# A change to a kernel

A Trainium2 kernel in raw Bass. Each change is traced through the code before it is run; then its result is given, and at the end why.

## The inputs

The reference program's inputs, by name, type and shape:

~~~text
x: float32 [3125, 128]
src: int32 [100000]
dst: int32 [100000]
edge_type_8: int32 [100000]
edge_weight1: float32 [100000, 1]
L0_gnn_W1l: float32 [128, 128]
L0_gnn_b1: float32 [128]
L0_gnn_W1r: float32 [128, 128]
L0_gnn_W2l: float32 [128, 128]
L0_gnn_b2: float32 [128]
L0_gnn_W2r: float32 [128, 128]
L1_gnn_q_w0: float32 [128, 128]
L1_gnn_q_b0: float32 [128]
L1_gnn_k_w0: float32 [128, 128]
L1_gnn_k_b0: float32 [128]
L1_gnn_v_w0: float32 [128, 128]
L1_gnn_v_b0: float32 [128]
L1_gnn_s_w0: float32 [128, 128]
L1_gnn_s_b0: float32 [128]
L1_gnn_q_w1: float32 [128, 128]
L1_gnn_q_b1: float32 [128]
L1_gnn_k_w1: float32 [128, 128]
L1_gnn_k_b1: float32 [128]
L1_gnn_v_w1: float32 [128, 128]
L1_gnn_v_b1: float32 [128]
L1_gnn_s_w1: float32 [128, 128]
L1_gnn_s_b1: float32 [128]
L2_gnn_Wq: float32 [128, 128]
L2_gnn_bq: float32 [128]
L2_gnn_Wk: float32 [128, 128]
L2_gnn_bk: float32 [128]
L2_gnn_Wv: float32 [128, 128]
L2_gnn_bv: float32 [128]
L2_gnn_Wo: float32 [128, 128]
L2_gnn_bo: float32 [128]
L2_gnn_edge_bias: float32 [8, 8]
L2_gnn_W1: float32 [128, 128]
L2_gnn_b1: float32 [128]
L2_gnn_W2: float32 [128, 128]
L2_gnn_b2: float32 [128]
L2_gnn_g1: float32 [128]
L2_gnn_be1: float32 [128]
L2_gnn_g2: float32 [128]
L2_gnn_be2: float32 [128]
L3_gnn_W1: float32 [128, 128]
L3_gnn_b1: float32 [128]
L3_gnn_W2: float32 [128, 128]
L3_gnn_b2: float32 [128]
~~~

## The kernel

This version passes the check below. Parts that the changes do not touch are left out, as marked.

~~~python
from contextlib import ExitStack
import concourse.bass as bass
from concourse import mybir
F32 = mybir.dt.float32
BF16 = mybir.dt.bfloat16
F8 = mybir.dt.float8e4
I32 = mybir.dt.int32
U8 = mybir.dt.uint8
ALU = mybir.AluOpType
ACT = mybir.ActivationFunctionType
AX = mybir.AxisListType
P = 128
N = 3125
E = 100000
D = 128
HEADS = 8
CH = D // HEADS
TYPES = 8
NB = 25
NX = N // NB
NP = P
NODES = NP * NB
EVEN = 112
GROUP = 7
RING = 4
LOOPS = 28
# ... lines 27 to 34 left out
LO = 64
HI = NODES // LO
AW = D + 2 * HEADS
# ... lines 38 to 44 stand in the diff
PIECE = NB // PIECES
NEG = -1.0e30
SCALE = CH ** -0.5
EPS = 1e-5
# ... lines 49 to 55 stand in the diff
    "sage1": [["T_agg0"], ["lin0"], ["T_h1"]],
    "sage2": [["T_agg1"], ["lin1"], [], [], ["T_in2"], ["qkvs2"]],
    "conv1": [["T_in3"], ["qkvs3"]],
    "conv2": [[], [], ["T_in4"], ["qkv4"]],
    "graph": [["T_att4"], ["wo4"], [], [], ["T_ffn4"], ["up4"], ["down4"], [], [], []],
# ... lines 61 to 76 stand in the diff
    plan, at, done, by_vector, taken = {}, 0, [], [], {False: 0, True: 0}
    for phase, stages in PHASES.items():
        for stage, b in in_stages(phase):
# ... lines 80 to 89 left out
def gnn_kernel(nc, A):
    JOB, TAKEN, BY_VECTOR = job_plan()
    MARK = {}
    NORM = {}
    def job_end(name, b):
        first, n = JOB[name, b]
        return TAKEN[first + n - 1]
    ctx = ExitStack()
    with ctx:
        def sb(name, shape, dt=F32):
            return ctx.enter_context(nc.sbuf_tensor(name, shape, dt))
        def sem(name):
            return ctx.enter_context(nc.semaphore(name))
# ... lines 103 to 109 left out
        sorted_edges = dram("sorted_edges", [EPAD, 4], I32)
# ... lines 111 to 117 stand in the diff
        ring_plain = arena[:, 0:RING * GROUP * D].rearrange("p (s j w) -> p s j w", s=RING, j=GROUP)
        TABLE_AT = RING * GROUP * D
        parts3 = arena[0:NP, TABLE_AT:TABLE_AT + 3 * NB * D // 2].bitcast(BF16).rearrange(
            "p (a i f) -> p a i f", a=3, f=D)
        TILE_AT = TABLE_AT + 3 * NB * D // 2
        tile_no = arena[0:NP, TILE_AT:TILE_AT + NB * P // 2].bitcast(BF16).rearrange("p (i e) -> p i e", e=P)
        PICK_AT = TILE_AT + NB * P // 2
# ... lines 125 to 131 stand in the diff
        src_i = sb("src_i", [P, STEPS], I32)
# ... lines 133 to 149 left out
        zero_bf = sb("zero_bf", [P, LO], BF16)
# ... lines 151 to 158 stand in the diff
        sort_half = sb("sort_half", [P, P])
# ... lines 160 to 162 left out
        before = sb("before", [P, 1], I32)
# ... lines 164 to 187 left out
        LS = sb("LS", [P, RING, HEADS, GROUP + 1])
        DE = sb("DE", [P, 2, 2, HEADS, GROUP])
        LD = sb("LD", [P, 2, HEADS, GROUP + 1])
# ... lines 191 to 196 stand in the diff
        KN = KEEP[:, :].rearrange("p (i f) -> p i f", f=D)
        def node_rows(k):
            w = AW if KINDS[k] == ATT else D
            return last_rows[:, 0:NB * w].rearrange("p (i f) -> p i f", f=w)
# ... lines 201 to 209 left out
        MORE_AT = NB * P + STEPS + GROUP * TYPES * (1 + HEADS)
        bias_flat = bias[:, :, :].rearrange("p t h -> p (t h)")
        brow = bias_flat[0:1, NB * P:NB * P + 17 * D].rearrange("p (i f) -> p i f", f=D)
# ... lines 213 to 219 stand in the diff
        OS = [work[:, GD + (2 + b) * GS:GD + (3 + b) * GS] for b in range(2)]
        lohi = work[:, 0:2 * STEPS].rearrange("p (a t) -> p a t", a=2)
        lohi_i = work[:, 2 * STEPS:4 * STEPS].bitcast(I32).rearrange("p (a t) -> p a t", a=2)
# ... lines 223 to 230 left out
        made_at = {0: [(bias_flat, 0), (bias_flat, HOT), (work, 2 * STEPS), (work, LOW_AT + 17 * D)],
                   1: [None] * RING + [(work, MORE_AT), (work, MORE_AT + HOT)]}
        hot_made = {k: [at and at[0][0:NP, at[1]:at[1] + HOT].bitcast(BF16).rearrange("p (i e) -> p i e", e=P)
                        for at in made_at[k]] for k in made_at}
# ... lines 235 to 240 stand in the diff
        def by_edge(a):
# ... lines 242 to 244 left out
        banks_ps = ctx.enter_context(nc.psum_tensor("banks_ps", [P, 4 * 512], F32))
        bank = [banks_ps[:, b * 512:(b + 1) * 512] for b in range(4)]
        pair_ps = ctx.enter_context(nc.psum_tensor("pair_ps", [P, 2 * 512], F32))
        hist_ps, flag_ps = pair_ps[:, 0:512], pair_ps[:, 512:1024]
        iota_ps = flag_ps[:, 384:384 + LO]
        ebias_ps = flag_ps[:, 448:448 + HEADS * TYPES].rearrange("p (h k) -> p h k", k=TYPES)
        cin_ps = ctx.enter_context(nc.psum_tensor("cin_ps", [P, 512], F32))
        cout_ps = ctx.enter_context(nc.psum_tensor("cout_ps", [P, 512], F32))
        dB = [banks_ps[:, b * GS:(b + 1) * GS] for b in range(2)]
        prod = pair_ps[:, 0:GD].rearrange("p (j f) -> p j f", j=GROUP)
        next_q = pair_ps[:, GD:GS]
# ... lines 256 to 261 stand in the diff
        s_edges = sem("edges_loaded")
# ... lines 263 to 268 left out
        s_vec = sem("vec_done")
        s_pe = sem("pe_jobs")
        s_act = sem("act_jobs")
        s_evict = sem("projections_taken")
# ... lines 273 to 294 left out
        s_small = sem("pick_onehots_narrowed")
# ... lines 296 to 302 stand in the diff
        s_att = sem("att_steps")
        s_weigh = sem("weights_exped")
# ... lines 305 to 311 left out
        s_kvq = [sem(f"kvq_stored{i}") for i in range(QBUF)]
# ... lines 313 to 318 left out
        s_node = [sem(f"node_rows_landed{b}") for b in range(NBLK)]
        s_out = sem("output_stored")
        def picks(k, s):
            return PICKS[k][s] if k in PICKS else 0
# ... lines 323 to 326 left out
        def made_number(k, it, s):
            each = [len(made(k, i)) for i in range(RING)]
            return (it - 1) * sum(each) + (0 if k == 0 else RING * (LOOPS - 1)) + sum(each[:s])
        def kept(k, s):
            return [] if k == 0 else units(k, s)[:1] if k == 1 else units(k, s)
        def kept_loads(k, it, u):
            before = [j for j in PICKS if j < k and any(u == v for s in range(RING) for v, _ in kept(j, s))]
            return 16 * (len(before) * (LOOPS - 1) + it)
        def two_on(it, s):
            return (it, s + 2) if s + 2 < RING else (it + 1, s + 2 - RING)
        pick_base, picked_before = {}, 0
        for k in PICKS:
            pick_base[k] = picked_before
# ... lines 340 to 345 stand in the diff
        idx_per = {SUM: 1, MAX: 1, ATT: 4}
        agg_base, att_base, land_base, weigh_base, idx_base = {}, {}, {}, {}, {}
# ... lines 348 to 390 left out
        def att_number(k):
            return [j for j in range(PASSES) if KINDS[j] == ATT].index(k)
# ... lines 393 to 405 left out
        def _(v):
            done = [0]
            def step(ins, mark=None):
                done[0] += 1
                ins.then_inc(s_vec, 1)
                v.wait_ge(s_vec, done[0])
                if mark:
                    MARK[mark] = done[0]
# ... lines 414 to 416 left out
            def tiles(a, b):
                return a[0:NP, BLOCKS[b][0]:BLOCKS[b][1], :]
# ... lines 419 to 422 left out
            def moments(name, src, b):
                b0, b1 = BLOCKS[b]
                for i in range(b0, b1):
                    ins = v.bn_stats(bn_st[0:NP, i, :], src[0:NP, i, :])
                step(ins)
                for i in range(b0, b1):
                    ins = v.bn_aggr(mean_var[0:NP, i, :], bn_st[0:NP, i, :])
# ... lines 430 to 433 left out
            def rectified(src, dst, b):
                for i in range(*BLOCKS[b]):
                    ins = v.tensor_scalar(dst[0:NP, i, :], src[0:NP, i, :], mean_var[0:NP, i, 0:1], 0.0,
# ... lines 437 to 442 left out
            def mapped(name, src, dst, b, row, more, mark=None):
                for i in range(*BLOCKS[b]):
                    ins = v.scalar_tensor_tensor(src[0:NP, i, :], src[0:NP, i, :], mean_var[0:NP, i, 0:1],
# ... lines 446 to 448 left out
                for i in range(*BLOCKS[b]):
                    ins = v.scalar_tensor_tensor(dst[0:NP, i, :], src[0:NP, i, :], rinv[0:NP, i:i + 1], more(i),
# ... lines 451 to 498 left out
                counted(v.tensor_copy(type_i[:, :], edges_back[:, :, 2]), first + 2)
            step(v.memset(src_i[:, :], 0))
            step(v.memset(dst_i[:, :], N))
            step(v.memset(type_i[:, :], 0))
            step(v.memset(before[:, :], -1), "pads")
            for stage, b in in_stages("start"):
                if stage == 0:
                    if b == 0:
# ... lines 507 to 585 left out
            def one_hot(k, it, s, piece):
# ... lines 587 to 592 left out
                ins = v.tensor_tensor(hot_made[k][u][:, t0:t1, :],
# ... lines 594 to 602 left out
            def take_apart(k):
# ... lines 604 to 610 left out
                rest = left[k]
# ... lines 612 to 625 left out
            def edge_bias(it, s, part):
# ... lines 627 to 634 left out
                elif part == 1:
                    v.tensor_tensor(bias_k,
                                    hot_ty.unsqueeze(2).to_broadcast([P, GROUP, HEADS, TYPES]),
                                    ebias_ps.unsqueeze(1).to_broadcast([P, GROUP, HEADS, TYPES]),
                                    ALU.mult).then_inc(s_bias, 1)
                else:
                    v.tensor_reduce(bias[:, bass.ds(first, GROUP), :], bias_k, AX.X, ALU.add).then_inc(s_bias, 1)
            def part_a(k, it, s, g):
                b = s % 2
                n = 0
                def chain(ins):
                    nonlocal n
                    n += 1
                    ins.then_inc(s_att, 1)
                    v.wait_ge(s_att, after_a(k, g, n))
                first = it * (RING * GROUP) + s * GROUP
                wide = [P, GROUP, D]
                v.wait_ge(s_laid, g + (att_number(k) * GROUPS + 1))
                v.nop(nofuse=True)
# ... lines 654 to 659 stand in the diff
                if k == 4:
                    chain(v.tensor_tensor(scores, scores, bias[:, bass.ds(first, GROUP), :], ALU.add))
# ... lines 662 to 672 left out
            def part_b(k, it, s, g):
                b = s % 2
                n = 0
                def chain(ins):
                    nonlocal n
                    n += 1
                    ins.then_inc(s_att, 1)
                    v.wait_ge(s_att, after_b(k, g, n))
                v.wait_ge(s_weigh, g * 3 + (weigh_base[k] + 3))
                v.wait_ge(s_on, g + (att_number(k) * GROUPS + 1))
                chain(v.tensor_tensor_scan(flat(LS[:, s, :, :]), flat(LD[:, b, :, :]), flat(LA[b][:, :, :]),
                                           0.0, ALU.mult, ALU.add))
                vals = ring[:, s, :, D:2 * D].rearrange("p j (h c) -> p j h c", c=CH)
                wts = LA[b][:, :, 1:GROUP + 1].rearrange("p h j -> p j h").unsqueeze(3).to_broadcast(
                    [P, GROUP, HEADS, CH])
                chain(v.tensor_tensor(by_edge(msg[b]).rearrange("p j (h c) -> p j h c", c=CH), vals, wts,
                                      ALU.mult))
                if not (isinstance(g, int) and g < 2):
                    v.wait_ge(s_rows, g * 3 + (rows_base[k] - 3))
                chain(v.tensor_tensor_scan(OS[b], dB[b], msg[b], 0.0, ALU.mult, ALU.add))
                assert n == B_STEPS
            def carry_scan(k):
                v.wait_ge(s_cin, cin_count(k))
                turned = cin_ps[:, 0:3 * P].rearrange("p (a q) -> p a q", a=3)
                if KINDS[k] == SUM:
# ... lines 698 to 700 left out
                else:
# ... lines 702 to 707 left out
                    v.wait_ge(s_cexp, att_number(k) + 1)
# ... lines 709 to 761 left out
            def prepare_weights():
# ... lines 763 to 768 left out
                parts = brow3[0:1, :, :], brow_low[:, 0, :, :], brow_low[:, 1, :, :]
# ... lines 770 to 825 left out
                step(v.tensor_copy(last_i[0:NP, :], end), "last")
# ... lines 827 to 851 left out
            def projected(k, name, b, n_w):
                b0, b1 = BLOCKS[b]
                used = kvq_count(k, b) - 16 * kvq_stores(b)
                if b == 0:
# ... lines 856 to 861 stand in the diff
                    v.wait_ge(s_pe, j + 1)
                    if n_w == 4:
                        v.tensor_tensor(KN[0:NP, i, :], ps[:, 3 * D:4 * D], bias_row[0:NP, 3 * D:4 * D], ALU.add)
# ... lines 865 to 870 stand in the diff
# ... lines 871 to 878 left out
# ... lines 879 to 917 stand in the diff
                    plus(tiles(XR, b), tiles(node_rows(3), b)[:, :, 0:D], b)
                    moments("in4", XR, b)
                    rectified(XR, H, b)
                elif stage == 1:
# ... lines 922 to 928 stand in the diff
            for stage, b in in_stages("graph"):
                if stage == 0:
                    attended(4, b, f"att4_{b}")
                elif stage == 2:
                    v.wait_ge(s_act, job_end("wo4", b))
# ... lines 934 to 936 left out
                elif stage == 7:
                    v.wait_ge(s_act, job_end("down4", b))
# ... lines 939 to 961 left out
        def _(act):
# ... lines 963 to 969 left out
            def laid(name, b, dst, func=ACT.Copy):
                b0, b1 = BLOCKS[b]
                j = JOB[name, b][0]
                act.wait_ge(s_pe, j + 1)
                act.activation(dst[0:NP, b0:b1, :],
                               bank[j % 4][0:NP, 0:(b1 - b0) * D].rearrange("p (i f) -> p i f", f=D), func)\
                    .then_inc(s_act, 1)
# ... lines 977 to 980 left out
            def scale_rows(name, b):
                act.wait_ge(s_vec, MARK[f"rinv_{name}_{b}"])
                for i in range(*BLOCKS[b]):
                    ins = act.activation(H[0:NP, i, :], H[0:NP, i, :], ACT.Copy, scale=rinv[0:NP, i:i + 1])
# ... lines 985 to 997 left out
            def number_tiles(k, it, s):
                (u, j), n = made(k, s)[0], made_number(k, it, s)
                at = it * (RING * GROUP) + (s * GROUP + j)
                act.copy(pick_src[u % RING], src_i[:, at:at + 1].to_broadcast([P, NP])).then_inc(s_col, 1)
# ... lines 1002 to 1004 left out
            def narrow(k, it, s):
                (u, _), n = made(k, s)[0], made_number(k, it, s)
                act.wait_ge(s_onehot, n + 1)
                if n:
                    act.wait_ge(s_kept, 16 * n)
                act.copy(hot_small[:, :], hot_made[k][u].rearrange("p i e -> p (i e)"), saturate=False)\
                    .then_inc(s_small, 1)
            def weigh(k, s, g):
                b = s % 2
                act.wait_ge(s_att, after_a(k, g, A_STEPS[k]))
                act.activation(LD[:, b, :, 1:GROUP + 1], DE[:, b, 0, :, :], ACT.Exp).then_inc(s_weigh, 1)
                act.activation(LA[b][:, :, 1:GROUP + 1], DE[:, b, 1, :, :], ACT.Exp).then_inc(s_weigh, 1)
                act.activation(dB[b].rearrange("p (h c t) -> p h c t", h=HEADS, c=CH)[:, :, :, 1:GROUP + 1],
                               DE[:, b, 0, :, :].unsqueeze(2).to_broadcast([P, HEADS, CH, GROUP]), ACT.Exp)\
                    .then_inc(s_weigh, 1)
            def carry_on(s, to):
                act.copy(LA[to][:, :, 0], LS[:, s, :, GROUP])
                act.copy(column(msg[to], 0), column(OS[1 - to], GROUP)).then_inc(s_on, 1)
            def lay_rows(k, it, s, g):
                act.wait_ge(s_att, after_b(k, g, B_STEPS))
                if not (isinstance(it, int) and g == GROUPS - 1):
                    carry_on(s, 1 - s % 2)
                act.wait_ge(s_store[s], it * 16 + store_base(k))
                act.copy(out_att[:, s, :, 0:D], by_edge(OS[s % 2])).then_inc(s_rows, 1)
                act.copy(out_att[:, s, :, D:D + HEADS],
                         MS[:, s, :, 1:GROUP + 1].rearrange("p h j -> p j h")).then_inc(s_rows, 1)
                act.copy(out_att[:, s, :, D + HEADS:AW],
                         LS[:, s, :, 1:GROUP + 1].rearrange("p h j -> p j h")).then_inc(s_rows, 1)
            def lay_queries(k, it, s, g, far):
# ... lines 1034 to 1036 left out
                if far:
                    act.wait_ge(s_query, done * (16 * GROUP))
                    act.copy(prod, far_q).then_inc(s_laid, 1)
                else:
                    act.wait_ge(s_window[at], it * 16 + (att_number(k) * LOOPS + 1) * 16)
# ... lines 1042 to 1047 stand in the diff
                lay_queries(k, 0, 0, 0, far)
                act.wait_ge(s_vec, MARK[f"cleared{k}"])
                carry_on(RING - 1, 0)
                weigh(k, 0, 0)
                lay_queries(k, 0, 1, 1, far)
                def groups(it):
                    for s in range(RING):
                        g = it * RING + s
                        weigh(k, (s + 1) % RING, g + 1)
# ... lines 1057 to 1062 stand in the diff
                else:
                    for it in range(LOOPS - 1):
# ... lines 1065 to 1091 left out
            def carry_exps(k):
                act.wait_ge(s_vec, MARK[f"carry_in{k}"])
                act.activation(carE[:, :, :], carE[:, :, :], ACT.Exp).then_inc(s_cexp, 1)
                act.wait_ge(s_vec, MARK[f"head_in{k}"])
# ... lines 1096 to 1103 left out
            act.wait_ge(s_vec, MARK["ordered"])
            run_pass(0)
            for stage, b in in_stages("sage1"):
                if stage == 0:
                    turned("T_agg0", b, aT)
                elif stage == 1:
                    laid("lin0", b, H, ACT.Relu)
# ... lines 1111 to 1143 stand in the diff
                if stage == 0:
# ... lines 1145 to 1174 left out
        def _(pe):
# ... lines 1176 to 1179 left out
            def turn(name, b, src):
                b0, b1 = BLOCKS[b]
                ps = open_bank(JOB[name, b][0])
                for i in range(b0, b1):
                    ins = pe.transpose(ps[:, (i - b0) * NP:(i - b0 + 1) * NP], src[0:NP, i, 0:D], ident[0:NP, 0:NP])
                ins.then_inc(s_pe, 1)
            def linear(name, b, terms, b_at, xt_name, more=None):
                b0, b1 = BLOCKS[b]
                ps = open_bank(JOB[name, b][0])
                pe.wait_ge(s_act, job_end(xt_name, b))
                for i in range(b0, b1):
# ... lines 1191 to 1195 left out
                    ins = pe.matmul(acc, ones_bf[:, 0:NP], brow3[:, b_at, :], start=False, stop=True)
                ins.then_inc(s_pe, 1)
            def project(name, b, w_at, n_w, xt_name):
                b0, b1 = BLOCKS[b]
                pe.wait_ge(s_act, job_end(xt_name, b))
                for i in range(b0, b1):
                    ps = open_bank(JOB[name, b][0] + i - b0)
                    pe.matmul(ps[0:NP, 0:n_w * D], aT[:, i * NP:(i + 1) * NP], W[:, w_at:w_at + n_w, :],
                              start=True, stop=True).then_inc(s_pe, 1)
            def carry_turns(k):
# ... lines 1206 to 1210 left out
                for i in range(n):
                    src = tails[:, i, :] if KINDS[k] == ATT else out_plain[:, RING - 1, GROUP - 1, :]
                    ins = pe.transpose(cin_ps[:, i * P:(i + 1) * P], src, ident[:, :])
                ins.then_inc(s_cin, 1)
                pe.wait_ge(s_vec, MARK[f"carry{k}"])
                for i in range(n):
                    ins = pe.transpose(cout_ps[:, i * P:(i + 1) * P], tails[:, i, :], ident[:, :])
                ins.then_inc(s_cout, 1)
            def across(k, it, s):
                for u, _ in made(k, s):
                    pe.wait_ge(s_col, made_number(k, it, s) + 1)
# ... lines 1222 to 1224 left out
            def pick(k, it, s):
                for unit in units(k, s):
                    u, _ = unit
                    if unit in kept(k, s):
                        pe.wait_ge(s_back8[u], kept_loads(k, it, u))
                        hot = hot_kept[u]
                    else:
                        pe.wait_ge(s_onehot, made_number(k, it, s) + 1)
# ... lines 1233 to 1235 left out
                    for t in range(NB):
# ... lines 1237 to 1242 stand in the diff
                    for j in range(GROUP):
                        ins = pe.matmul(hist_ps[0:HI, 0:LO], hot_hi[:, s % 2, j, :], hot_lo[:, s % 2, j, :],
                                        start=False, stop=False, skip_group_check=True)
                    ins.then_inc(s_hist, 1)
            def pick_rows(k):
                last = LOOPS - 1
                pe.wait_ge(s_act, job_end({0: "T_h0", 1: "T_h1", 5: "down4", 6: "lin5"}[k], NBLK - 1))
                pe.wait_ge(s_vec, MARK[f"parts{k}"])
# ... lines 1251 to 1293 left out
            for stage, b in in_stages("sage1"):
                if stage == 0:
                    pe.wait_ge(s_vec, MARK[f"agg0_{b}"])
# ... lines 1297 to 1299 left out
                else:
                    pe.wait_ge(s_act, job_end("lin0", b))
# ... lines 1302 to 1304 left out
            for stage, b in in_stages("sage2"):
                if stage == 0:
                    pe.wait_ge(s_vec, MARK[f"agg1_{b}"])
# ... lines 1308 to 1310 left out
                elif stage == 4:
                    pe.wait_ge(s_norm, NORM["in2", b])
# ... lines 1313 to 1318 stand in the diff
                    pe.wait_ge(s_vec, MARK[f"in3_{b}"])
# ... lines 1320 to 1325 stand in the diff
                    pe.wait_ge(s_norm, NORM["in4", b])
# ... lines 1327 to 1332 stand in the diff
                    pe.wait_ge(s_vec, MARK[f"att4_{b}"])
                    turn("T_att4", b, node_rows(4))
                elif stage == 1:
                    linear("wo4", b, [(aT, wi["L2_gnn_Wo"])], bi["L2_gnn_bo"], "T_att4", H)
                elif stage == 4:
                    pe.wait_ge(s_vec, MARK[f"ffn4_{b}"])
                    turn("T_ffn4", b, T2)
                elif stage == 5:
                    b0, b1 = BLOCKS[b]
                    ps = open_bank(JOB["up4", b][0])
                    pe.wait_ge(s_act, job_end("T_ffn4", b))
# ... lines 1344 to 1349 left out
            for stage, b in in_stages("gin1"):
                if stage == 0:
                    pe.wait_ge(s_vec, MARK[f"z5_{b}"])
# ... lines 1353 to 1364 left out
        def _(sp):
# ... lines 1366 to 1384 left out
            for b, (b0, b1) in enumerate(BLOCKS):
                sp.wait_ge(s_norm, NORM["h0", b])
                sp.dma_start(block_of(table[0], b), H[0:NP, b0:b1, :]).then_inc(s_table, 16)
# ... lines 1388 to 1397 left out
                .then_inc(s_weights, 16)
# ... lines 1399 to 1404 stand in the diff
                        if KINDS[k] == ATT:
# ... lines 1406 to 1408 left out
                        sp.dma_start(dst[:, g * (GROUP * w):(g + 1) * (GROUP * w)],
# ... lines 1410 to 1416 stand in the diff
                                load_kept(k, it + 1, s)
            def keep(k, it, s):
                if made(k, s) and it not in (0, LOOPS):
                    (u, _), n = made(k, s)[0], made_number(k, it, s)
                    sp.wait_ge(s_small, n + 1)
                    sp.dma_start(kept_hots[(it - 1) * KEPT + u], hot_small[:, :]).then_inc(s_kept, 16)
            def begin_loads(k):
                if k:
                    sp.wait_ge(s_kept, 16 * (made_number(0 if k == 1 else 1, LOOPS, 0)))
                    sp.wait_ge(s_vec, MARK[f"parts{k}"])
                    for s in range(RING):
                        load_kept(k, 1, s)
            def load_kept(k, it, s):
                for i, unit in enumerate(units(k, s)):
                    if unit in kept(k, s):
                        u, _ = unit
# ... lines 1433 to 1439 stand in the diff
            def store_kvq(k, name):
                at, after = by_part(qtable[k][:, 0:D]), by_part(qtable[k][:, D:2 * D])
                for b, (b0, b1) in enumerate(BLOCKS):
# ... lines 1443 to 1445 left out
                    sp.wait_ge(s_evict, job_end(name, b))
                    sp.dma_start(block_of(table[k], b), rows3[:, :, 0:2 * D]).then_inc(done, 16)
                    sp.dma_start(at[:, b0:b1, :], queries).then_inc(done, 16)
                    if b == 0:
                        sp.dma_start(after[:, 0:b1 - 1, :], queries[:, 1:b1, :]).then_inc(done, 16)
                        for p0, p1 in ((0, EVEN), (EVEN, NP - 1)):
                            sp.dma_start(after[p0:p1, NB - 1, :], queries[1 + p0:1 + p1, 0, :]).then_inc(done, 16)
                    else:
                        sp.dma_start(after[:, b0 - 1:b1 - 1, :], queries).then_inc(done, 16)
# ... lines 1455 to 1498 left out
        def _(pool):
# ... lines 1500 to 1509 left out
            pool.affine_select(out=upper[:, :], in_=upper[:, :], compare_op=ALU.is_gt, fill=0.0, base=0,
                               pattern=[[1, HI]], channel_multiplier=-1).then_inc(s_const, 1)
# ... lines 1512 to 1514 left out
            def rows_of_group(k, s, n=GROUP):
                for j in range(n):
                    row = ring[:, s, j, :] if KINDS[k] == ATT else ring_plain[:, s, j, :]
                    fetch(row, table[k], near_idx[:, s, 0, j:j + 1], s_land[s])
# ... lines 1519 to 1521 left out
                pool.nop(nofuse=True)
# ... lines 1523 to 1529 stand in the diff
                for j in range(GROUP):
                    fetch(far_q[:, j, :], qtable[k].rearrange("n (a f) -> (n a) f", a=2),
                          near_idx[:, s, 1, j:j + 1], s_query)
            def run_pass(k):
                if KINDS[k] == ATT:
                    for b in range(NBLK - QBUF, NBLK):
                        pool.wait_ge(s_kvq[b % QBUF], kvq_count(k, b))
# ... lines 1537 to 1553 left out
                with pool.Else():
                    for it in range(LOOPS):
                        for s in range(RING):
                            staged(k, it, s)
# ... lines 1558 to 1564 stand in the diff
                    pool.wait_ge(s_vec, MARK["heads"])
# ... lines 1566 to 1568 left out
                pool.wait_ge(s_vec, MARK[f"head{k}"])
# ... lines 1570 to 1572 left out
                if k == 0:
                    pool.wait_ge(s_vec, MARK["last"])
# ... lines 1575 to 1626 left out
~~~

## The check

Each version is built for the chip and then run in the instruction-level simulator with its race detector on. The run must end, and the outputs must be finite and agree with the reference within bounds. A version can fail by a data race, a semaphore race, a deadlock, NaN or inf, wrong values, a read of memory that it has not written, or a refusal by the build. The simulator fills memory that was never written with NaN and refuses most reads of bytes that still belong to an earlier tile. The race detector takes semaphore waits and drains, with what follows from them, as order. Queue order serves between TensorE's matmuls and transposes, except in the row-tile case below; on another engine it does not order a compute instruction's write after an earlier compute instruction's read, whatever the distance. It also counts as data races, when nothing orders them, two engines on one PSUM bank and 32-partition quadrant, reads included; two matmuls from different row tiles of one tiling mode into one bank and quadrant; and two Pool instructions in which different Q7 cores both read or both write the same 16 partitions, the cores being counted from each operand's start partition. A wait on an engine's compute instruction covers its earlier compute instructions. Most reads of SBUF or PSUM bytes last written under another tensor's name are refused, padding included.

## Change 1, to the kernel above

~~~diff
--- before.py
+++ after.py
@@ -38,7 +38,7 @@
 PER_BANK = 4
 BLOCKS = [(b, min(b + PER_BANK, NB)) for b in range(0, NB, PER_BANK)]
 NBLK = len(BLOCKS)
-QBUF = 4
+QBUF = 3
 LINEAR = 6
 BIASES = 17
 PIECES = 5
@@ -49,7 +49,8 @@
 SUM, ATT, MAX = "sum", "att", "max"
 KINDS = [SUM, SUM, ATT, ATT, ATT, MAX, MAX]
 PASSES = len(KINDS)
-PICKS = {0: [1, 1, 1, 1], 1: [2, 1, 2, 1], 5: [2, 1, 2, 1], 6: [2, 1, 2, 1]}
+WIDE = [1, 1, 1, 0]
+PICKS = {0: [1, 1, 1, 1], 1: [2, 1, 2, 1], 2: WIDE, 3: WIDE, 4: WIDE, 5: [2, 1, 2, 1], 6: [2, 1, 2, 1]}
 KEPT = 6
 PHASES = {
     "start": [[], [], ["T_h0"]],
@@ -61,16 +62,16 @@
     "gin1": [["T_z5"], ["lin5"]],
     "gin2": [["T_z6"], ["lin6"], []],
 }
-def in_stages(phase):
+def in_stages(phase, after=0):
     n = len(PHASES[phase])
-    for slot in range(NBLK + n - 1):
-        for stage in reversed(range(n)):
+    for slot in range(NBLK + n - 1 + after):
+        for stage in (*reversed(range(n)), *range(n, n + after)):
             if 0 <= slot - stage < NBLK:
                 yield stage, slot - stage
-def out_last(phase):
+def out_last(phase, after=0):
     last = len(PHASES[phase]) - 1
-    for slot in range(NBLK + last):
-        for stage in (*reversed(range(last)), last):
+    for slot in range(NBLK + last + after):
+        for stage in (*reversed(range(last)), *range(last, last + 1 + after)):
             if 0 <= slot - stage < NBLK:
                 yield stage, slot - stage
 def job_plan():
@@ -111,7 +112,8 @@
         node_info = dram("node_info", [2, HI * LO])
         bias_rows = dram("bias_rows", [BIASES * D])
         kept_hots = dram("kept_hots", [(LOOPS - 1) * KEPT, P, NB * P], F8)
-        arena = sb("arena", [P, RING * GROUP * 3 * D])
+        MIDDLE_AT = NB * AW + QBUF * PER_BANK * 3 * D
+        arena = sb("arena", [P, MIDDLE_AT + NB * D])
         ring = arena[:, 0:RING * GROUP * 2 * D].rearrange("p (s j w) -> p s j w", s=RING, j=GROUP)
         window = arena[:, RING * GROUP * 2 * D:RING * GROUP * 2 * D + WINDOWS * 2 * D].rearrange(
             "p (s w) -> p s w", s=WINDOWS)
@@ -125,7 +127,8 @@
         outs = sb("outs", [P, RING * GROUP * AW])
         out_plain = outs[:, 0:RING * GROUP * D].rearrange("p (s j w) -> p s j w", s=RING, j=GROUP)
         out_att = outs[:, :].rearrange("p (s j w) -> p s j w", s=RING, j=GROUP)
-        work = sb("work", [P, 7760])
+        LOWEST_AT = GROUP * D + 4 * (GROUP + 1) * D
+        work = sb("work", [P, LOWEST_AT + NB * D])
         XR = sb("XR", [P, NB, D])
         H = sb("H", [P, NB, D])
         KEEP = sb("KEEP", [P, NB * D])
@@ -151,8 +154,10 @@
         hot_small = sb("hot_small", [P, NB * P], F8)
         near_late = sb("near_late", [P, RING, GROUP], U8)
         near_idx = sb("near_idx", [P, RING, 2, GROUP], I32)
-        hot_lo = sb("hot_lo", [P, 2, GROUP, LO], BF16)
-        hot_hi = sb("hot_hi", [P, 2, GROUP, HI], BF16)
+        hot_both = sb("hot_both", [P, NB * P], F8)
+        HI_AT, HI_END = 2 * 2 * GROUP * LO, 2 * 2 * GROUP * (LO + HI)
+        hot_lo = hot_both[:, 0:HI_AT].bitcast(BF16).rearrange("p (b j n) -> p b j n", b=2, j=GROUP)
+        hot_hi = hot_both[:, HI_AT:HI_END].bitcast(BF16).rearrange("p (b j n) -> p b j n", b=2, j=GROUP)
         late = sb("late", [P, STEPS], U8)
         unsorted_i = sb("unsorted_i", [P, 1], I32)
         slow_i = sb("slow_i", [P, 1], I32)
@@ -191,6 +196,15 @@
         last_rows = arena[0:NP, 0:NB * AW]
         kvq = arena[0:NP, NB * AW:NB * AW + QBUF * PER_BANK * 3 * D].rearrange(
             "p (s i f) -> p s i f", s=QBUF, f=3 * D)
+        W2 = 2 * D
+        kv_high = arena[0:NP, NB * AW:MIDDLE_AT].bitcast(BF16).rearrange(
+            "p (s i f two) -> p s i f two", s=QBUF, i=PER_BANK, two=2)[:, :, :, 0:W2, 1]
+        kv_rest = [outs[0:NP, u * PER_BANK * W2:(u + 1) * PER_BANK * W2].rearrange("p (i f) -> p i f", f=W2)
+                   for u in range(3)]
+        split_at = {k: [a.bitcast(BF16).rearrange("p (i f) -> p i f", f=W2) for a in (
+                        KEEP[0:NP, :] if k == 4 else H[0:NP, :, :].rearrange("p i f -> p (i f)"),
+                        arena[0:NP, MIDDLE_AT:MIDDLE_AT + NB * D], work[0:NP, LOWEST_AT:LOWEST_AT + NB * D])]
+                    for k in range(PASSES) if KINDS[k] == ATT}
         T1 = outs[:, 0:NB * D].rearrange("p (i f) -> p i f", f=D)
         aT = work[:, 0:NODES]
         T2 = work[:, NB * D:2 * NB * D].rearrange("p (i f) -> p i f", f=D)
@@ -213,7 +227,7 @@
         LOW_AT = NB * P + STEPS
         brow_low = work[0:1, LOW_AT:LOW_AT + LINEAR * D].bitcast(BF16).rearrange("p (a i f) -> p a i f", a=2, f=D)
         brow_rest = work[0:1, LOW_AT + LINEAR * D:LOW_AT + 2 * LINEAR * D].rearrange("p (i f) -> p i f", f=D)
-        bias_row = work[:, 7760 - 4 * D:7760]
+        bias_row = hot_small[:, 0:16 * D].bitcast(F32)
         GD, GS = GROUP * D, (GROUP + 1) * D
         far_q = work[:, 0:GD].rearrange("p (j f) -> p j f", j=GROUP)
         msg = [work[:, GD + b * GS:GD + (b + 1) * GS] for b in range(2)]
@@ -235,6 +249,8 @@
         KEPT_AT = NB * P // 4
         kept_flat = [work[:, u * KEPT_AT:(u + 1) * KEPT_AT].bitcast(F8) for u in range(KEPT)]
         hot_kept = [a.rearrange("p (i e) -> p i e", e=P) for a in kept_flat]
+        wide_flat = [hot_small[:, :], hot_both[:, :]]
+        hot_wide = [a.rearrange("p (i e) -> p i e", e=P) for a in wide_flat]
         pick_at = [arena[:, PICK_AT + u * (NP + P // 2):] for u in range(RING)]
         pick_src = [a[:, 0:NP] for a in pick_at]
         pick_tile = [a[0:NP, NP:NP + P // 2].bitcast(BF16) for a in pick_at]
@@ -256,6 +272,7 @@
         LA = [ps[:, 0:HEADS * (GROUP + 1)].rearrange("p (h t) -> p h t", h=HEADS) for ps in (cin_ps, cout_ps)]
         pick_bank = [b[:, 0:3 * D].rearrange("p (a f) -> p a f", a=3)
                      for b in (bank[1], bank[2], bank[3], cin_ps, cout_ps, hist_ps)]
+        wide_bank = [ps[:, 2 * D:4 * D] for ps in (cin_ps, cout_ps)]
         source_bank = [bank[0][0:NP, u * P:(u + 1) * P] for u in range(RING)]
         s_x = [sem(f"x_loaded{b}") for b in range(NBLK)]
         s_spare = sem("spare_rows_filled")
@@ -296,7 +313,8 @@
         s_kept = sem("pick_onehots_stored")
         s_back8 = [sem(f"pick_onehots_loaded{u}") for u in range(KEPT)]
         s_pick = sem("rows_picked")
-        s_whole = sem("picked_parts_summed")
+        s_whole = sem("picked_rows_whole")
+        s_split = sem("kv_parts_laid")
         s_on = sem("carried_on")
         s_store = [sem(f"rows_stored{s}") for s in range(RING)]
         s_agg = sem("agg_steps")
@@ -340,6 +358,10 @@
             picked_before += sum(PICKS[k]) * (LOOPS - 1)
         def pick_number(k, it, s):
             return (it - 1) * sum(PICKS[k]) + (pick_base[k] + sum(PICKS[k][:s]))
+        def wide_picks(k):
+            return [(it, s) for it in range(1, LOOPS) for s in range(RING) if picks(k, s)]
+        def split_count(k, b):
+            return 2 * (NBLK * att_number(k) + b)
         def landed(k, it, s):
             each = 16 * (GROUP - picks(k, s))
             return it * each + (16 * GROUP + land_base[k][s])
@@ -654,6 +676,8 @@
                 chain(v.copy_predicated(prod, near_late[:, s, :].unsqueeze(2).to_broadcast(wide),
                                         next_q.unsqueeze(1).to_broadcast(wide)))
                 v.wait_ge(s_land[s], landed(k, it, s))
+                if picks(k, s) and not (isinstance(it, int) and it == 0):
+                    v.wait_ge(s_whole, pick_number(k, it, s) + 1)
                 chain(v.tensor_tensor(prod, prod, ring[:, s, :, 0:D], ALU.mult))
                 scores = UA[:, s, 1, :, 1:GROUP + 1].rearrange("p h j -> p j h")
                 chain(v.tensor_reduce(scores, prod.rearrange("p j (h c) -> p j h c", c=CH), AX.X, ALU.add))
@@ -856,6 +880,8 @@
                     v.wait_ge(s_brow, 16 * (att_number(k) + 1))
                 if used:
                     v.wait_ge(s_kvq[b % QBUF], used)
+                if b >= QBUF:
+                    v.wait_ge(s_split, split_count(k, b - QBUF) + 1)
                 for i in range(b0, b1):
                     j = JOB[name, b][0] + i - b0
                     ps = bank[j % 4][0:NP, :]
@@ -865,6 +891,20 @@
                     v.tensor_tensor(kvq[:, b % QBUF, i - b0, :], ps[:, 0:3 * D], bias_row[0:NP, 0:3 * D],
                                     ALU.add).then_inc(s_evict, 1)
                 v.wait_ge(s_evict, job_end(name, b))
+            def take_high(k, b):
+                n = BLOCKS[b][1] - BLOCKS[b][0]
+                step(v.tensor_tensor(kv_rest[b % 3][:, 0:n, :], kvq[:, b % QBUF, 0:n, 0:W2],
+                                     kv_high[:, b % QBUF, 0:n, :], ALU.subtract), f"rest{k}_{b}")
+            def take_middle(k, b):
+                b0, b1 = BLOCKS[b]
+                v.wait_ge(s_split, split_count(k, b) + 2)
+                step(v.tensor_tensor(split_at[k][2][:, b0:b1, :], kv_rest[b % 3][:, 0:b1 - b0, :],
+                                     split_at[k][1][:, b0:b1, :], ALU.subtract),
+                     f"parts{k}" if b == NBLK - 1 else None)
+            def clear_carries(k, name):
+                v.wait_ge(s_evict, job_end(name, NBLK - 1))
+                step(v.memset(banks_ps[:, :], 0.0))
+                step(v.memset(work[:, GD:GD + 4 * GS], 0.0), f"cleared{k}")
             def plus(dst, a, b, mark=None):
                 step(v.tensor_tensor(dst, dst, a, ALU.add), mark)
             run_pass(0)
@@ -879,39 +919,48 @@
             run_pass(1)
             carry_scan(1)
             join_heads(1)
-            for stage, b in out_last("sage2"):
+            for stage, b in out_last("sage2", 2):
                 if stage == 0:
                     joined(1, b, "agg1")
                 elif stage == 5:
                     projected(2, "qkvs2", b, 4)
+                    take_high(2, b)
+                    if b == NBLK - 1:
+                        clear_carries(2, "qkvs2")
+                elif stage == 7:
+                    take_middle(2, b)
                 elif stage == 2:
                     v.wait_ge(s_act, job_end("lin1", b))
-                    plus(tiles(XR, b), tiles(T2, b), b)
+                    plus(tiles(XR, b), tiles(node_rows(1), b), b)
                     moments("in2", XR, b)
                     rectified(XR, H, b)
                 elif stage == 3:
                     inverse_root("in2", b)
-            def clear_carries(k, name):
-                v.wait_ge(s_evict, job_end(name, NBLK - 1))
-                step(v.memset(banks_ps[:, :], 0.0))
-                step(v.memset(work[:, GD:GD + 4 * GS], 0.0), f"cleared{k}")
-            clear_carries(2, "qkvs2")
             run_pass(2)
             carry_scan(2)
             join_heads(2)
-            for stage, b in out_last("conv1"):
+            for stage, b in out_last("conv1", 2):
                 if stage == 0:
                     attended(2, b)
                     plus(tiles(node_rows(2), b)[:, :, 0:D], tiles(KN, b), b, f"in3_{b}")
-                else:
+                elif stage == 1:
                     projected(3, "qkvs3", b, 4)
-            clear_carries(3, "qkvs3")
+                    take_high(3, b)
+                    if b == NBLK - 1:
+                        clear_carries(3, "qkvs3")
+                elif stage == 3:
+                    take_middle(3, b)
             run_pass(3)
             carry_scan(3)
             join_heads(3)
-            for stage, b in out_last("conv2"):
+            for stage, b in out_last("conv2", 2):
                 if stage == 3:
                     projected(4, "qkv4", b, 3)
+                    take_high(4, b)
+                    if b == NBLK - 1:
+                        clear_carries(4, "qkv4")
+                elif stage == 5:
+                    take_middle(4, b)
                 elif stage == 0:
                     attended(3, b)
                     plus(tiles(XR, b), tiles(KN, b), b)
@@ -922,7 +971,6 @@
                     inverse_root("in4", b)
             xr3 = XR[0:NP, :, :]
             step(v.tensor_tensor(xr3, xr3, affine[0:NP, 3, :].unsqueeze(1).to_broadcast([NP, NB, D]), ALU.add))
-            clear_carries(4, "qkv4")
             run_pass(4)
             carry_scan(4)
             join_heads(4)
@@ -1042,6 +1090,17 @@
                     if s % PER_WINDOW == 0:
                         act.copy(next_q, window[:, at, D:2 * D])
                     act.copy(prod, window[:, at, 0:D].unsqueeze(1).to_broadcast([P, GROUP, D])).then_inc(s_laid, 1)
+            def lay_pick(k, it, s):
+                if picks(k, s):
+                    act.wait_ge(s_pick, pick_number(k, it, s) + 1)
+                    act.copy(ring[:, s, GROUP - 1, :], wide_bank[s % 2]).then_inc(s_whole, 1)
+            def split(k, name, b):
+                (b0, b1), n = BLOCKS[b], BLOCKS[b][1] - BLOCKS[b][0]
+                high, middle, _ = split_at[k]
+                act.wait_ge(s_evict, job_end(name, b))
+                act.copy(high[:, b0:b1, :], kv_high[:, b % QBUF, 0:n, :]).then_inc(s_split, 1)
+                act.wait_ge(s_vec, MARK[f"rest{k}_{b}"])
+                act.copy(middle[:, b0:b1, :], kv_rest[b % 3][:, 0:n, :]).then_inc(s_split, 1)
             def att_pass(k, far):
                 for s in range(RING):
                     stage_group(k, 0, s, far)
@@ -1057,6 +1116,7 @@
                         lay_queries(k, it + (s + 2) // RING, (s + 2) % RING, g + 2, far)
                         lay_rows(k, it, s, g)
                         stage_group(k, it + 1, s, far)
+                        lay_pick(k, it + 1, s)
                 if far:
                     with act.Fori(0, LOOPS - 1) as it:
                         groups(it)
@@ -1111,33 +1171,39 @@
                 else:
                     turned("T_h1", b, KEEP)
             run_pass(1)
-            for stage, b in in_stages("sage2"):
+            for stage, b in in_stages("sage2", 1):
                 if stage == 0:
                     turned("T_agg1", b, aT)
                 elif stage == 1:
-                    laid("lin1", b, T2, ACT.Relu)
+                    laid("lin1", b, node_rows(1), ACT.Relu)
                 elif stage == 2:
                     take_root("in2", b)
                 elif stage == 3:
                     scale_rows("in2", b)
                 elif stage == 4:
                     turned("T_in2", b, aT)
+                elif stage == 6:
+                    split(2, "qkvs2", b)
             act.wait_ge(s_vec, MARK["windows"])
             slow = act.value_load(slow_i[0:1, 0:1], min_val=0, max_val=1)
             run_pass(2)
             carry_exps(2)
-            for stage, b in in_stages("conv1"):
+            for stage, b in in_stages("conv1", 1):
                 if stage == 0:
                     turned("T_in3", b, aT, ACT.Relu)
+                elif stage == 2:
+                    split(3, "qkvs3", b)
             run_pass(3)
             carry_exps(3)
-            for stage, b in in_stages("conv2"):
+            for stage, b in in_stages("conv2", 1):
                 if stage == 0:
                     take_root("in4", b)
                 elif stage == 1:
                     scale_rows("in4", b)
                 elif stage == 2:
                     turned("T_in4", b, aT)
+                elif stage == 4:
+                    split(4, "qkv4", b)
             run_pass(4)
             carry_exps(4)
             for stage, b in in_stages("graph"):
@@ -1237,6 +1303,19 @@
                         ins = pe.matmul(pick_bank[u], hot[:, t, :], parts3[:, :, t, :],
                                         start=(t == 0), stop=(t == NB - 1))
                     ins.then_inc(s_pick, 1)
+            def pick_wide(k):
+                last_in = {}
+                pe.wait_ge(s_vec, MARK[f"parts{k}"])
+                for n, (it, s) in enumerate(wide_picks(k)):
+                    pe.wait_ge(s_back8[s], kept_loads(k, it, s))
+                    if s % 2 in last_in:
+                        pe.wait_ge(s_whole, last_in[s % 2])
+                    last_in[s % 2] = pick_number(k, it, s) + 1
+                    for t in range(NB):
+                        for a, part in enumerate(split_at[k]):
+                            ins = pe.matmul(wide_bank[s % 2], hot_wide[n % 2][:, t, :], part[:, t, :],
+                                            start=(t == 0 and a == 0), stop=(t == NB - 1 and a == 2))
+                    ins.then_inc(s_pick, 1)
             def count_degrees(k, it, s):
                 if k == 0:
                     pe.wait_ge(s_hot, (it * RING + (s + 1)) * 2)
@@ -1313,6 +1392,7 @@
                     turn("T_in2", b, H)
                 elif stage == 5:
                     project("qkvs2", b, wi["L1_gnn_k_w0"], 4, "T_in2")
+            pick_wide(2)
             carry_turns(2)
             for stage, b in in_stages("conv1"):
                 if stage == 0:
@@ -1320,6 +1400,7 @@
                     turn("T_in3", b, node_rows(2))
                 else:
                     project("qkvs3", b, wi["L1_gnn_k_w1"], 4, "T_in3")
+            pick_wide(3)
             carry_turns(3)
             for stage, b in in_stages("conv2"):
                 if stage == 2:
@@ -1327,6 +1408,7 @@
                     turn("T_in4", b, H)
                 elif stage == 3:
                     project("qkv4", b, wi["L2_gnn_Wk"], 3, "T_in4")
+            pick_wide(4)
             carry_turns(4)
             for stage, b in in_stages("graph"):
                 if stage == 0:
@@ -1399,6 +1481,9 @@
             def store_rows(k):
                 w = AW if KINDS[k] == ATT else D
                 dst = rows[KINDS[k]].rearrange("(p t) f -> p (t f)", t=STEPS)
+                if KINDS[k] == ATT:
+                    load_wide(k, 0)
+                    load_wide(k, 1)
                 for it in range(LOOPS):
                     for s in range(RING):
                         g = it * RING + s
@@ -1410,7 +1495,11 @@
                                      slot_out(k, s).rearrange("p j f -> p (j f)")).then_inc(s_store[s], 16)
                         if k in hot_made:
                             keep(k, *two_on(it, s))
-                        if k in PICKS and it + 1 < LOOPS:
+                        if KINDS[k] == ATT:
+                            for n, (on_it, on_s) in enumerate(wide_picks(k)):
+                                if n > 1 and max(on_it * RING + on_s - 7, 0) == g:
+                                    load_wide(k, n)
+                        elif it + 1 < LOOPS:
                             if (it, s) == (0, 0):
                                 begin_loads(k)
                             elif it:
@@ -1433,7 +1522,16 @@
                         if it > 1:
                             sp.wait_ge(s_pick, pick_number(k, it - 1, s) + (i + 1))
                         sp.dma_start(kept_flat[u], kept_hots[(it - 1) * KEPT + u]).then_inc(s_back8[u], 16)
+            def load_wide(k, n):
+                it, s = wide_picks(k)[n]
+                if n > 1:
+                    sp.wait_ge(s_pick, pick_base[k] + (n - 1))
+                sp.dma_start(wide_flat[n % 2], kept_hots[(it - 1) * KEPT + s]).then_inc(s_back8[s], 16)
             def spread_biases(k):
+                if k == 2:
+                    sp.wait_ge(s_kept, 16 * made_number(1, LOOPS, 0))
+                else:
+                    sp.wait_ge(s_pick, pick_base[k])
                 first, n = bi[FIRST_BIAS[k]], 3 + (k != 4)
                 sp.dma_start(bias_row[:, 0:n * D], bias_rows[first * D:(first + n) * D].partition_broadcast(P))\
                     .then_inc(s_brow, 16)
@@ -1523,7 +1621,7 @@
             def far_group(k, it, s):
                 g = it * RING + s
                 staged(k, it, s)
-                rows_of_group(k, s)
+                rows_of_group(k, s, GROUP - (0 if isinstance(it, int) and it == 0 else picks(k, s)))
                 if not (isinstance(it, int) and g == 0):
                     pool.wait_ge(s_laid, g + att_number(k) * GROUPS)
                     pool.nop(nofuse=True)
@@ -1558,7 +1656,7 @@
                             if s % PER_WINDOW == 0:
                                 at = s // PER_WINDOW
                                 fetch(window[:, at, :], qtable[k], near_idx[:, s, 1, 0:1], s_window[at])
-                            rows_of_group(k, s)
+                            rows_of_group(k, s, GROUP - (picks(k, s) if it else 0))
             def fetch_nodes(k):
                 w = AW if KINDS[k] == ATT else D
                 if k == 0:
~~~

### Trace

1. Hunks in order.
- QBUF goes from 4 to 3, so kvq has three slots.
- PICKS gains passes 2, 3 and 4 with WIDE = [1,1,1,0].
- in_stages and out_last take `after`, which adds trailing stages.
- arena becomes MIDDLE_AT + NB*D, work becomes LOWEST_AT + NB*D.
- hot_lo and hot_hi become views of hot_both.
- kv_high, kv_rest and split_at are new views over arena, outs, H, KEEP and work.
- bias_row moves to hot_small.
- wide_flat is hot_small and hot_both; wide_bank is columns 256 to 511 of cin_ps and cout_ps.
- s_split is new and s_whole is renamed. wide_picks and split_count are new.
- VectorE: part_a waits s_whole; take_high and take_middle are new; clear_carries moves into the stage loops; lin1 output moves from T2 to node_rows(1).
- ScalarE: lay_pick and split. TensorE: pick_wide. SP: load_wide and new waits in spread_biases. Pool: picked rows are no longer fetched.

2. Layout. MIDDLE_AT = 25*144 + 3*4*384 = 8208, and arena ends at 11408 words. ring ends at 7168 and window starts there. Old parts3 starts at 3584 and ends at 8384, tile_no ends at 9984, and the four pick areas end at 10752, so everything earlier still fits. LOWEST_AT = 896 + 4096 = 4992 and work ends at 8192; msg and OS end at 4992, below the third part. hot_both holds 3200 bytes, against 1792 + 1400 = 3192 for the old pair. Growth is 2624 + 1728 + 8 = 4360 bytes; the total cannot be formed from the printed lines.

3. Does the split lose bits? kv_high takes element 1 of each bf16 pair, the upper half of the fp32 word. The rest is exact, the middle rounds it to bf16, and the lowest part takes what remains: 8 + 8 + 8 bits. All three are summed in fp32 under a one-hot. Values hold.

4. kvq reuse, block b = 3 in slot 0. `v.wait_ge(s_split, split_count(k, b - QBUF) + 1)` covers ScalarE's read of block 0's upper halves, `used` the stores, and take_high's own `step` the VectorE read. kv_rest[b % 3]: take_middle(b-3) ran one slot earlier, after s_split reached its second count. Both reuses are ordered.

5. Can Pool gather into ring (arena 0 to 7167) while split still reads kvq slot 0 (from 3600)? Pool's printed wait is only on stores. near_idx must be staged first, and `stage_group(k, 0, s, far)` stands on ScalarE after the last split. staged's body is left out, so its exact wait is not visible; a gather must at least wait for its indices.

6. bias_row in hot_small. For k = 2, `sp.wait_ge(s_kept, 16 * made_number(1, LOOPS, 0))` is 16*(27*2 + 4*27) = 16*162, every stored one-hot. For k = 3 and 4 the wait is for all picks of the previous ATT pass. The load that overwrites bias_row follows store_kvq if SP issues that first, where `sp.wait_ge(s_evict, job_end(name, b))` ends the reads. The call order is left out.

7. Do loads and picks lock up? wide_picks gives n = 0 (1,0), 1 (1,1), 2 (1,2), 3 (2,0), 4 (2,1), 5 (2,2). Load 2 goes at g = 0 and waits for pick 0. Load 3 goes at g = 1 and waits for pick 1. Load 5 goes at g = 3 and waits for pick 3, which needs s_whole of (1,2); ScalarE gives that after lay_rows of g = 2. The last, n = 80 (27,2), goes at g = 110 - 7 = 103, ahead of the group that needs it. The chain moves. Within one `s_back8[s]`, consecutive loads are three picks apart, and each load waits for the pick two before it, so the increments do not mix.

8. Operands of pick_wide: fp8 one-hot against bf16 rows of 256, with fp32 output of 256 columns (1 KiB) at half a bank. One `start` and one `stop` bracket 75 matmuls. Legal on the printed lines. Row GROUP-1 goes to `ring[:, s, GROUP - 1, :]`, 256 wide, after lay_rows has waited for part_b of the old values.

9. Who else is on those banks? `wide_bank = [ps[:, 2 * D:4 * D] for ps in (cin_ps, cout_ps)]`, while `LA = [ps[:, 0:HEADS * (GROUP + 1)]...  for ps in (cin_ps, cout_ps)]`. Each of cin_ps and cout_ps is [P, 512] fp32, exactly one 2 KiB bank. LA lies in columns 0 to 63 and wide_bank in columns 256 to 511 of the same bank, both over all 128 partitions. The bytes are disjoint, but the Trainium skill's page "PSUM — Partial Sum Buffer" says a collision goes by bank and quadrant, not by address, with disjoint columns measured to collide.

10. Is TensorE ordered against LA in pass 2? pick_wide(2), n = 0, waits for `MARK["parts2"]` and `s_back8[0]`, then writes cin_ps 75 times. ScalarE in att_pass runs `carry_on(RING - 1, 0)`, which writes LA[0][:, :, 0] in cin_ps, then `weigh(k, 0, 0)`, which writes LA[0] from `DE` after `s_att`. VectorE's part_b for g = 0 scans LA[0] and reads it again as wts. part_a at it = 0 skips the s_whole wait (`not (isinstance(it, int) and it == 0)`). The printed waits of carry_on, weigh and part_b name s_vec, s_att, s_weigh, s_on and s_rows; none is on s_pick. Conversely nothing in pick_wide waits for s_weigh, s_on or s_att. Could the load pacing order them? load_wide(k, 0) and load_wide(k, 1) are issued before the store loop, so picks 0 and 1 have no link to any group of the pass.

11. A middle trip: pick (2,1), n = 4, writes cout_ps once load 4 lands, issued at g = 2, and s_whole of (1,1) is reached, after lay_rows of g = 1. Meanwhile ScalarE goes on to weigh odd groups into LA[1] in cout_ps and VectorE scans it. s_whole protects wide_bank's own columns from the next pick, but does not order these later accesses to LA. The conflict recurs throughout the pass.

12. A second form: lay_pick's ScalarE read of wide_bank[s % 2] can share the bank with VectorE's reads of LA. At g = 0, lay_pick(1, 0) reads cin_ps after part_b of g = 0, and part_b of g = 2 comes only after weigh(2), later in ScalarE's order, so this one is held by s_weigh. The TensorE side has no such hold.

13. The earlier MAX and SUM passes put pick_bank on cin_ps and cout_ps, but there LA is not in use; only the ATT passes bring both together.

14. Weighing: space and hidden SP order stay open but show no fault. The unordered TensorE writes against ScalarE writes and VectorE reads in cin_ps and cout_ps exist on every schedule, from pick 0 of pass 2 on, before any output could be compared. A reported PSUM bank conflict is the forecast.

Verdict before the run: it fails with a data race (chance of passing: 6 in 100).

### Result

The version failed with a data race.

~~~text
PsumBankConflict: PSUM bank conflict (core 0): PE WRITE(cin_ps) and the earlier Activation WRITE(cin_ps) both use PSUM bank 6, partitions 0-31, and nothing orders them: the earlier instruction is Activation instruction #857 and engine PE is only synchronized with Activation instructions through #837.
Prior Instruction I-24177 : ACT TensorCopy wait:S[vec_done]>=199 out=[dt.float32@cin_ps_set:[[512, 128], [8, 8]]] in=[dt.float32@LS_set+199:[[256, 128], [8, 8]]] 
Current Instruction I-41381 :  PE Matmult wait:S[pick_onehots_loaded0]>=448 out=[dt.float32@cin_ps_set+256:[[512, 128], [1, 256]]] in=[dt.bfloat16@H_set:[[6400, 128], [1, 256]], dt.float8e4@hot_small_set:[[3200, 128], [1, 128]]] start_tensor_calc=True stop_tensor_calc=False tile_size=(128, 128) tile_position=(0, 0) 
~~~

## Trying a fix

Steps 9 and 10 found it: `wide_bank` shares banks with `LA`. Activation #857 is `carry_on` writing `cin_ps` columns 0, 8, to 56; I-41381 is pick 0 at column 256; PE knows Activation only through #837. `LA` needs memory outside PSUM; `sort_half` holds exactly 2*64 words, likely idle by then.

~~~diff
--- before.py
+++ after.py
@@ -270,5 +270,6 @@
         prod = pair_ps[:, 0:GD].rearrange("p (j f) -> p j f", j=GROUP)
         next_q = pair_ps[:, GD:GS]
-        LA = [ps[:, 0:HEADS * (GROUP + 1)].rearrange("p (h t) -> p h t", h=HEADS) for ps in (cin_ps, cout_ps)]
+        LA_W = HEADS * (GROUP + 1)
+        LA = [sort_half[:, b * LA_W:(b + 1) * LA_W].rearrange("p (h t) -> p h t", h=HEADS) for b in range(2)]
         pick_bank = [b[:, 0:3 * D].rearrange("p (a f) -> p a f", a=3)
                      for b in (bank[1], bank[2], bank[3], cin_ps, cout_ps, hist_ps)]
~~~

With both `LA` halves in SBUF, only the picks use `cin_ps` and `cout_ps` while groups run, and `s_whole` orders their reuse. Existing waits on `LA` bytes stay valid and no space is added. The risk is a left-out use of `sort_half` in the attention passes, or a fault in the split, the loads or the Pool's reuse of `arena` that this conflict hid. Success is somewhat more likely than failure. Chance of passing: 62 in 100.

The patched version passed the check.

The run confirms that `LA` can live in `sort_half` under the checker; the patched version was not run on a chip. That `sort_half` is idle in the attention passes was a guess at left-out lines; the pass bears it out for the checked run. The patch cures the fault: TensorE no longer shares a bank with `LA` accesses, and no wait is added. It gives up the separate use of `sort_half` and the place of `LA` in PSUM; every part of the change stays.

## Why change 1 failed

The Trainium skill's page "PSUM — Partial Sum Buffer" decides the case: engines must be ordered by bank and quadrant, whatever columns they touch. Before the change the attention passes had no picks, so while their groups ran the printed lines left these two banks to ScalarE and VectorE, whose accesses to `LA` are ordered by `s_weigh`, `s_on` and `s_att`.

A chip would be harmed if the accesses overlapped: the PSUM page keeps engines apart by bank and quadrant even at disjoint columns, and in measured collisions ScalarE writes were mostly dropped.

The trace in hindsight. Steps 9 and 10 decided it. Recounted: MIDDLE_AT 8208, arena 11408, work 8192, growth 4360 bytes, 162 stored one-hots, load 80 at g = 103; all agree. Step 14 holds: the missing order is there on every schedule from pick 0, and only an actual overlap depends on timing. Step 13 is wrong to call the MAX passes "earlier": `KINDS` runs them after the attention passes, which leaves its point about `LA` standing. Step 12 puts VectorE's part_b of g = 2 after a later weigh; this agrees with the printed order. Steps 5 and 6 rest on left-out lines (`staged`, SP call order); the patched version leaves those places alone and passed, which settles them for the checker. So it does for the space total that step 2 could not form, since the patch adds no tensor.

To carry over. When a matmul output is placed in spare columns of a PSUM tensor, list every other engine's use of that bank, in the quadrants that the matmul writes, during the same phase, and check that waits or drains, directly or through a chain, order each against the matmul; disjoint columns are not enough.
